# A change to a kernel

A Trainium2 kernel in raw Bass. Each change is traced through the code before it is run; then its result is given, and at the end why.

## The inputs

The reference program's inputs, by name, type and shape:

~~~text
x: float32 [4, 256, 48, 48]
L0_conv_w1: float32 [128, 256, 7, 7]
L0_conv_b1: float32 [128]
L0_conv_w2: float32 [49, 128, 1, 1]
L0_conv_b2: float32 [49]
L0_conv_bn_gamma: float32 [49]
L0_conv_bn_beta: float32 [49]
L0_conv_bn_mean: float32 [49]
L0_conv_bn_var: float32 [49]
L0_ffn_Wr: float32 [256, 8]
L0_ffn_br: float32 [8]
L0_ffn_W1: float32 [8, 256, 512]
L0_ffn_b1: float32 [8, 512]
L0_ffn_W2: float32 [8, 512, 256]
L0_ffn_b2: float32 [8, 256]
L0_ffn_gamma: float32 [256]
L0_ffn_beta: float32 [256]
~~~

## The kernel

This version passes the check below. Parts that the changes do not touch are left out, as marked.

~~~python
from contextlib import ExitStack
import concourse.bass as bass
from concourse import mybir
from concourse.bass import ds
ALU = mybir.AluOpType
ACT = mybir.ActivationFunctionType
# ... lines 7 to 12 stand in the diff
B, C, HH, WW = 4, 256, 48, 48
KS = 7
ROWS = [3, 0, 1, 2, 4, 5, 6]
TAPS = KS * KS
SIDE = HH // 2
IMGS = B * 4
# ... lines 19 to 23 left out
TR = 4
TT = TR * SIDE
NT = SIDE // TR
BI = IMGS // B
MO = 6
TILES = SIDE // MO
# ... lines 30 to 35 left out
V_TURNS = CC * NT // 2
# ... lines 37 to 41 left out
LN_STEPS = 2 * NT + 2
LN_SLOT = {1: 1, 3: 2, 7: 3, 9: 4}
SPLIT_SLOT = {0: 0, 3: 1, 5: 2, 9: 3}
Y_STEPS = 2 + 8 * (PAIRS - 1) + 2
# ... lines 46 to 52 stand in the diff
        self.eng, self.sem, self.base, self.n = eng, sem, run * per, first
    def did(self, ins):
        self.n += 1
        ins.then_inc(self.sem, 1)
    def settle(self):
        after(self.eng, self.sem, self.base + self.n)
    def at(self, n):
        assert self.n == n, (self.n, n)
# ... lines 61 to 75 left out
def toom_tables():
    import numpy as np
    data, taps, back = np.zeros((NP, NP)), np.zeros((NP, KS)), np.zeros(NP)
    for k in range(NP):
        roots = [p for j, p in enumerate(POINTS) if j != k]
# ... lines 81 to 94 left out
def data_table():
# ... lines 96 to 104 left out
    return t.reshape(TT, VCOLS)
# ... lines 106 to 113 left out
TB = BROWS * SIDE
NB = -(-SIDE // BROWS)
# ... lines 116 to 132 left out
ADDED = 2
# ... lines 134 to 140 left out
def spread_table():
    import numpy as np
    g = np.zeros((LO + TAPS, len(EDGE) + 1, GW), np.float16)
    for v, w in enumerate([SIDE // 2] + EDGE):
# ... lines 145 to 149 left out
def mix_phase(nc, xt, w1g, b1, w2, b2, bn_gamma, bn_beta, bn_mean, bn_var, ident_d, spread_d, data_d, tap_d, xs_d, attn_d, ln_d, t_d, stat_d,
              mean, ident, const_loads):
# ... lines 152 to 162 left out
    with ExitStack() as ctx:
        def sb(name, shape, dt):
            return ctx.enter_context(nc.sbuf_tensor(name, shape, dt))
        def ps(name, shape):
            return ctx.enter_context(nc.psum_tensor(name, shape, F32))
        def sem(name):
            return ctx.enter_context(nc.semaphore(name))
        U = sb("U", [P, NP, 2, PIECES, CMID], F16)
        V = sb("V", [P, 2, 2, NP, CC, BI, ROWT], F16)
        xall = sb("xa", [P, XBUFS, NT, C], F32)
        xa = xall[0:TT]
        work = sb("work", [P, 12 * BW + 2 * MAP], F32)
        E = sb("E", [TT, BI, NT * TAPS + EPAD - TAPS], F32)
        xs_all = sb("xs1", [P, 2 * NT * 2 * C], F16)
        xs = xs_all[0:TT, :].rearrange("p (s t a c) -> p s t a c", s=2, t=NT, a=2)
        spare = sb("spare", [1, 1], F32)
        Td = sb("Td", [TT, VCOLS], F32)
        Gt = sb("Gt", [OG * KS, NP * OG], F32)
        st = sb("st", [TT, 2, NT, 6], F32)
        mv = sb("mv", [TT, 2, NT, 2], F32)
        ve = sb("ve", [TT, 2, NT], F32)
        nmean = sb("nmean1", [TT, IMGS, NT], F32)
        sized = sb("sized", [TT, IMGS, NT], F32)
        sizes = sb("sizes", [TT, IMGS, NT], F32)
        order = sb("order", [TT, TT], F32)
        shift = sb("shift1", [TT, 2, NT], F32)
        rstd = sb("rstd", [TT, 2, NT], F32)
        mhalf = sb("mhalf", [TT, NT], F32)
        mx = sb("mx", [TT, BI, NT], F32)
        sm = sb("sm", [TT, BI, NT], F32)
# ... lines 193 to 199 stand in the diff
        sg = sb("sg", [P, PAIRS_OG, 4], F32)
        dg = sb("dg", [OG * KS, 2, OG * KS], F32)
        back_w = sb("back_w", [CMID, 1], F32)
# ... lines 203 to 205 left out
        aTs = work[0:TAPS, 12 * BW:].bitcast(F16).rearrange("p (i a n) -> p i a n", i=2, a=2)
        at = 12 * BW
        ln_rows = work[0:IMGS * NT, at:at + 2 * TT].rearrange("p (w x) -> p w x", w=2)
        at += 2 * TT
# ... lines 210 to 223 left out
        G = Uf[0:LO + TAPS, 0:GW * (len(EDGE) + 1)].rearrange("p (v x) -> p v x", x=GW)
        A, ends = [{}, {}], {2: G_COLS}
        for g, (_, imgs, _) in enumerate(GROUPS):
            homes = ((Vf[0], (0, 0)), (Vf[0], (0, 1)), (Vf[0], (-1, 0)), (Uf, (1, 0)), (Uf, (-1, 1)), (Uf, (1, 1)))
            for k, (flat, part) in enumerate(homes):
                home = (0, 0, 0, 2, 2, 2)[k] if g == 0 else 3
                A[g][part], ends[home] = spread_part(flat if g == 0 else Vf[1], ends.get(home, 0), part[0], imgs)
# ... lines 231 to 236 left out
        XT = 2 * NB * C
        acc = Uf[0:TB, at + 2 * XT:at + 4 * XT].bitcast(F32).rearrange("p (s t c) -> p s t c", s=2, t=NB)
        X_HOMES = [at, at + XT, (NP - 3) * UP, (NP - 2) * UP]
        X = [Uf[0:TB, h:h + XT].rearrange("p (t a c) -> p a t c", a=2, t=NB) for h in X_HOMES]
# ... lines 241 to 253 left out
        pL = ps("pL", [P, 512])
        pA = ps("pA", [P, 2, 512])
        pC = pA[:, 1, :]
        spread_banks = [pV[:, 0, :], pV[:, 1, :], pL]
# ... lines 258 to 268 left out
        uhi_ready = sem("uhi_ready")
        u_ready = sem("u_ready")
        bn_step = sem("bn_step")
# ... lines 272 to 277 stand in the diff
        xlo_split = sem("xlo_split")
        ln_step = sem("ln_step")
        rstd_step = sem("rstd_step1")
# ... lines 281 to 311 left out
        acc_step = sem("acc_step")
# ... lines 313 to 322 left out
        tokens_summed = sem("tokens_summed")
        shifts_summed = sem("shifts_summed")
        mean_step = sem("mean_step")
# ... lines 326 to 329 left out
        ITEMS = [(g, d, h, k) for g, (_, _, slot) in enumerate(GROUPS) for d, h in HHS for k in range(SIDE // slot)]
# ... lines 331 to 339 left out
        def items_of(slots, key, first):
            if key not in slots:
                return range(0)
            at = first + sum(v for k, v in slots.items() if k < key)
# ... lines 344 to 384 left out
        def l_bank(b, i):
            return pV[:, 0, :] if b == B - 1 and i % 2 == 0 else pL
        def a_bank(b, i, h):
            if b < B - 1:
                return pA[:, h, :]
            return (pL, pV[:, 0, :])[h] if i == 2 else (pA[:, 0, :], pV[:, 1, :])[h]
# ... lines 391 to 394 left out
        def map_to(n, hl, h):
# ... lines 396 to 398 left out
            return map_rows(aT[g][hl * LO:hl * LO + TAPS, n - GROUPS[g][0], :], h)
        def map_from(b, i, h):
            if h == 0:
                return a_bank(b, i, 0)[0:TAPS, 0:(NB - 1) * TB].rearrange("p (t r w) -> p t r w", t=NB - 1, w=SIDE)
            return a_bank(b, i, 1)[0:TAPS, 0:TL].rearrange("p (r w) -> p r w", w=SIDE)
        def sizes_of(b, numbers):
            return numbers[:, BI * (b - 1):BI * b if b < B - 1 else IMGS, :].rearrange("p n t -> p (n t)")
        def sizes_bank(b):
            return pL[0:TT, 304:304 + BI * NT * (1 if b < B - 1 else 2)]
# ... lines 408 to 411 left out
        def _(sp):
            def load_x(n):
# ... lines 414 to 417 left out
                src = xt[n * PIX:(n + 1) * PIX, :].rearrange("(t p) c -> p t c", p=TT)
                sp.dma_start(xa[:, s], src).then_inc(x_loaded[s], 16)
            def store_xs(n):
                sp.wait_ge(xlo_split, n + 1)
                dst = xs_d[n * PIX:(n + 1) * PIX].rearrange("(t p) a c -> p t (a c)", p=TT)
# ... lines 423 to 430 left out
            sp.dma_start(ident[:, :], ident_d).then_inc(id_loaded, 16)
# ... lines 432 to 437 left out
            for k, v in enumerate((b2, bn_gamma, bn_beta, bn_mean, bn_var)):
                sp.dma_start(bnp[:, k:k + 1], v).then_inc(par_loaded, 16)
# ... lines 440 to 463 left out
            sp.dma_start(ln_d.rearrange("w (r p) -> r w p", p=TT), ln_rows).then_inc(ln_stored, 16)
# ... lines 465 to 467 left out
            for hl in range(2):
                sp.dma_start(aT[0][hl * LO:hl * LO + TAPS, 0:FILED, :],
# ... lines 470 to 491 left out
        def _(pool):
            nc.gpsimd.memset(mhalf[:, :], -0.5).then_inc(set_up, 1)
            nc.gpsimd.memset(ones[:, :], 1.0).then_inc(set_up, 1)
            nc.gpsimd.memset(E[:, :, NT * TAPS:], 0.0).then_inc(set_up, 1)
            pool.wait_ge(set_up, POOL_SET)
            def rsqrt(n):
# ... lines 498 to 507 left out
                nc.gpsimd.tensor_tensor(sized[:, n], sized[:, n], ones[0:TT, 0:NT], ALU.add).then_inc(size_step, 1)
# ... lines 509 to 513 left out
            nc.gpsimd.tensor_tensor(bnp[:, 6:7], bnp[:, 5:6], mhalf[0:TAPS, 0:1], ALU.pow).then_inc(bn_rstd, 1)
# ... lines 515 to 526 left out
            def clear(g, part):
                nc.gpsimd.memset(A[g][part][:, :, :, 0:(BROWS - R) * SIDE], 0.0).then_inc(a_zeroed, 1)
# ... lines 529 to 548 left out
        def _(act):
            def normalise_x(n):
                act.wait_ge(rstd_step, 2 * (n + 1))
                for t in range(NT):
# ... lines 553 to 561 left out
            def v_high(m):
# ... lines 563 to 566 left out
                nc.scalar.copy(v_out(0, m), v_in(m)).then_inc(vhi_ready, 1)
            def u_high(u):
                act.wait_ge(u_turned, u + 1)
                nc.scalar.copy(u_out(0, u), u_in(u)).then_inc(uhi_ready, 1)
# ... lines 571 to 582 left out
            def exp(b, i):
                act.wait_ge(sm_step, shifted(b, i))
                nc.scalar.activation(E[:, i, 0:NT * TAPS], E[:, i, 0:NT * TAPS], ACT.Exp).then_inc(exp_ready, 1)
            def a_high(b, i):
                n = BI * b + i
                if n == 0:
                    act.wait_ge(map_pads, 1)
                if n < FILED and n >= 2:
                    act.wait_ge(at_stored[n % 2], 16 * (n // 2))
                if n >= FILED:
                    act.wait_ge(maps_cleared, 1 if n < EARLY else 2)
                for h in range(2):
                    act.wait_ge(aT_ready, 2 * n + h + 1)
                    nc.scalar.copy(map_to(n, 0, h), map_from(b, i, h)).then_inc(ahi_ready, 1)
            def x_high(n):
# ... lines 598 to 600 left out
                nc.scalar.copy(xs[:, n % 2, :, 0, :], xa[:, n % XBUFS]).then_inc(xhi_split, 1)
            def evict(n):
# ... lines 603 to 605 left out
                if n >= TSB:
                    act.wait_ge(t_stored[n % TSB], 32 * (n // TSB))
                    act.wait_ge(t_step, (n - TSB + 1) * T_STEPS)
                    if n - TSB < ADDED * BI:
                        act.wait_ge(tokens_summed, n - TSB + 1)
                    else:
                        act.wait_ge(acc_step, NB * (n - TSB - ADDED * BI + 1))
                for t in range(NB):
                    rows, at = rows_of(t), t * IMGS + n
                    if t % 2 == 0:
                        act.wait_ge(o_ready, T_SUMS * n + t // 2 + 1)
                    nc.scalar.activation(ts_[n % TSB][0:rows, t, :], pM[0:rows, (T_SUMS * n + t // 2) % OBANKS, t % 2 * C:(t % 2 + 1) * C],
                                         ACT.Identity, bias=lnT[0:rows, 1, at:at + 1], scale=lnT[0:rows, 0, at:at + 1]).then_inc(t_made, 1)
# ... lines 619 to 622 left out
            def store_stats(b):
                act.wait_ge(stats_taken, b + 1)
                rows = stat_d[2 * b:2 * b + 2, :].rearrange("w (i x) -> (w i) x", i=BI)
                act.dma_start(rows[:, 0:(NB - 1) * TB].rearrange("q (t p) -> t q p", p=TB),
                              sT[0:(NB - 1) * 2 * BI, b % 2, :]).then_inc(stats_stored[b % 2], 16)
                act.dma_start(rows[:, (NB - 1) * TB:], sT[(NB - 1) * 2 * BI:, b % 2, 0:TL]).then_inc(stats_stored[b % 2], 16)
            def spread_high(items):
                for u in items:
# ... lines 631 to 637 left out
                    nc.scalar.copy(spread_to(0, u), spread_from(u)).then_inc(ahi_spread, 1)
# ... lines 639 to 644 left out
            for pair in range(PAIRS_OG):
# ... lines 646 to 651 left out
                    if j == NORM_AT and pair + 2 <= BI:
                        normalise_x(pair + 2)
                    if j == XHI_AT:
                        x_high(pair)
# ... lines 656 to 668 stand in the diff
                    if k % 2 == 1 and k // 2 < PAIRS:
                        copy_m(b, k // 2)
                    if LN_SLOT.get(k - 1) is not None and BI * (b + 1) + LN_SLOT[k - 1] < IMGS:
                        normalise_x(BI * (b + 1) + LN_SLOT[k - 1])
                    if b < B - 1:
                        v_high(m + 1)
                        if k in SPLIT_SLOT:
# ... lines 676 to 683 stand in the diff
                        spread_high(early_items(k, 0))
                        if k < NP - 1:
                            spread_high(early_items(k, 1))
# ... lines 687 to 689 left out
            for n in range(IMGS):
# ... lines 691 to 693 left out
                if n in TURN_AT:
                    a_high(B - 1, TURN_AT[n])
# ... lines 696 to 701 left out
        def _(dve):
            tt, stt = nc.vector.tensor_tensor, nc.vector.scalar_tensor_tensor
            Et = E[:, :, 0:NT * TAPS].rearrange("p i (t k) -> p i t k", k=TAPS)
            def ln(n):
                i = n % 2
                s = Steps(dve, ln_step, n, LN_STEPS)
                dve.wait_ge(x_loaded[n % XBUFS], 16 * (n // XBUFS + 1))
                for t in range(NT):
                    s.did(nc.vector.bn_stats(st[:, i, t, :], xa[:, n % XBUFS, t, :]))
                s.settle()
                carry(nc, spare[0:1, 0:1])
                for t in range(NT):
                    s.did(nc.vector.bn_aggr(mv[:, i, t, :], st[:, i, t, :]))
                s.settle()
                after(dve, size_step, 2 * n - 2)
                s.did(nc.vector.tensor_scalar(ve[:, i, :], mv[:, i, :, 1], 1e-6, None, ALU.add))
                s.did(nc.vector.tensor_scalar(nmean[:, n, :], mv[:, i, :, 0], -1.0, None, ALU.mult))
                s.at(LN_STEPS)
            def v_low(m):
                dve.wait_ge(vhi_ready, m + 1)
                tt(v_out(1, m), v_in(m), v_out(0, m), ALU.subtract).then_inc(vlo_ready, 1)
            def u_low(u):
                dve.wait_ge(uhi_ready, u + 1)
                tt(u_out(1, u), u_in(u), u_out(0, u), ALU.subtract).then_inc(u_ready, 1)
            def tap_scale(pair):
                if pair == 0:
                    dve.wait_ge(id_loaded, 16)
                for a in range(2):
                    dve.wait_ge(mag_ready, 2 * pair + a + 1)
                    nc.vector.tensor_scalar(dg[:, a, :], ident[0:OG * KS, 0:OG * KS], mags[:, 2 * pair + a:2 * pair + a + 1], None,
                                            ALU.mult).then_inc(mags_spread, 1)
                s = Steps(dve, sig_step, pair, SIG_STEPS)
                t, mine = sg[:, pair], slice(2 * pair * OG, 2 * (pair + 1) * OG)
                dve.wait_ge(bound_ready, pair + 1)
                s.did(nc.vector.tensor_reduce(t[:, 0:1], pM[:, 2, 0:2 * OG * KS], AX.X, ALU.max))
                s.settle()
                s.did(nc.vector.tensor_scalar(t[:, 0:1], t[:, 0:1], 2.0 ** -100, 2.0 ** 100, ALU.max, ALU.min))
                s.settle()
                s.did(nc.vector.tensor_scalar(t[:, 1:2].bitcast(U32), t[:, 0:1].bitcast(U32), 0x7F800000, None,
                                              ALU.bitwise_and))
                s.settle()
                s.did(nc.vector.tensor_scalar(t[:, 2:3], t[:, 1:2], 2.0 ** -TAP_BITS, None, ALU.mult))
                s.settle()
                s.did(nc.vector.reciprocal(t[:, 3:4], t[:, 2:3]))
                s.settle()
# ... lines 747 to 756 left out
            def y_points(b, p, between=()):
                s = Steps(dve, y_step, b, Y_STEPS, 0 if p == 0 else 8 * p - 6)
# ... lines 759 to 761 left out
                s.did(stt(sd[:, p % 2, 0, :], m, BACK[2 * p + 1], msb[:, p % 2, :], ALU.mult, ALU.add))
                s.did(stt(sd[:, p % 2, 1, :], m, -BACK[2 * p + 1], msb[:, p % 2, :], ALU.mult, ALU.add))
# ... lines 764 to 766 left out
                s.settle()
                if p == 1:
                    after(dve, logits_ready, BI * b)
                    for o in range(MO):
                        s.did(stt(y[o], tiles_of(sd[:, 1, o % 2, :]), a ** o, tiles_of(sd[:, 0, o % 2, :]),
                                  ALU.mult, ALU.add))
                else:
                    for o in range(MO):
                        s.did(stt(y[o], tiles_of(sd[:, p % 2, o % 2, :]), a ** o, y[o], ALU.mult, ALU.add))
            def y_end(b, which):
                s = Steps(dve, y_step, b, Y_STEPS, Y_STEPS - 2 + which)
                s.settle()
# ... lines 779 to 781 left out
                s.did(stt(y[o], m, BACK[k], y[o], ALU.mult, ALU.add))
            def shift_logits(b, i):
                s = Steps(dve, sm_step, b, SM_STEPS, shifted(b, i) - b * SM_STEPS - 3)
                L = l_bank(b, i)[0:TT, 0:NT * TAPS].rearrange("p (t k) -> p t k", t=NT)
                dve.wait_ge(logits_ready, BI * b + i + 1)
                s.did(nc.vector.tensor_reduce(mx[:, i, :], L, AX.X, ALU.max))
                s.settle()
                s.did(nc.vector.tensor_scalar(mx[:, i, :], mx[:, i, :], 0.0, None, ALU.max))
                s.settle()
                after(dve, aT_ready, 2 * (BI * (b - 1) + i + 1))
                s.did(stt(Et[:, i], L, 0.0, mx[:, i, :, None].broadcast_to([TT, NT, TAPS]),
                          ALU.max, ALU.subtract))
                s.at(shifted(b, i) - b * SM_STEPS)
            def normalise(b, i):
                n = BI * b + i
                s = Steps(dve, sm_step, b, SM_STEPS, normed(b, i) - b * SM_STEPS - 7)
# ... lines 798 to 800 left out
                s.did(nc.vector.tensor_reduce(sm[:, i, :], Et[:, i], AX.X, ALU.add))
                s.settle()
                s.did(stt(sm[:, i, :], sm[:, i, :], 1.0 / ATT_SCALE, sizes[:, n, :], ALU.mult, ALU.mult))
                s.settle()
                s.did(nc.vector.reciprocal(sm[:, i, :], sm[:, i, :]))
                s.settle()
                s.did(tt(Et[:, i], Et[:, i], sm[:, i, :, None].broadcast_to([TT, NT, TAPS]), ALU.mult))
                s.settle()
                centre = Et[:, i, :, CENTRE]
                s.did(stt(centre, mx[:, i, :], -ATT_SCALE, centre, ALU.mult, ALU.add))
                s.settle()
                s.did(nc.vector.tensor_scalar(centre, centre, ATT_SCALE, None, ALU.add))
                s.at(normed(b, i) - b * SM_STEPS)
            def a_low(b, i):
                n = BI * b + i
                for h in range(2):
                    dve.wait_ge(ahi_ready, 2 * n + h + 1)
                    tt(map_to(n, 1, h), map_from(b, i, h), map_to(n, 0, h), ALU.subtract).then_inc(alo_ready, 1)
            def x_low(n):
                dve.wait_ge(xhi_split, n + 1)
                tt(xs[:, n % 2, :, 1, :], xa[:, n % XBUFS], xs[:, n % 2, :, 0, :], ALU.subtract).then_inc(xlo_split, 1)
            def statistics(n):
                s = Steps(dve, t_step, n, T_STEPS)
                for t in range(NB):
                    rows = rows_of(t)
                    dve.wait_ge(t_made, NB * n + t + 1)
                    s.did(nc.vector.bn_stats(st2[0:rows, t, :], ts_[n % TSB][0:rows, t, :]))
                s.settle()
                for t in range(NB):
                    rows = rows_of(t)
                    s.did(nc.vector.bn_aggr(mv2[0:rows, t, :], st2[0:rows, t, :]))
                s.settle()
                after(dve, rstd_step2, 2 * n)
                s.did(nc.vector.tensor_scalar(ve2[:, :], mv2[:, :, 1], 1e-5, None, ALU.add))
                s.did(nc.vector.tensor_scalar(nmean2[:, :], mv2[:, :, 0], -1.0, None, ALU.mult))
                s.at(T_STEPS)
            def accumulate(n):
                b, i = n // BI, n % BI
                s = Steps(dve, acc_step, n - ADDED * BI, NB)
                s.settle()
                dve.wait_ge(rstd_step2, 2 * n + 1)
                if n == ADDED * BI:
                    dve.wait_ge(m_ready, NP * B)
                for t in range(NB):
                    rows = rows_of(t)
                    to, t_, r = acc[0:rows, b - ADDED, t, :], ts_[n % TSB][0:rows, t, :], rs[0:rows, b, t, 0, i:i + 1]
                    if i == 0:
                        s.did(nc.vector.tensor_scalar(to, t_, r, None, ALU.mult))
                    else:
                        s.did(stt(to, t_, r, to, ALU.mult, ALU.add))
                s.at(NB)
# ... lines 852 to 854 left out
            def take_ln():
# ... lines 856 to 858 left out
                for w, factor in enumerate((1.0 / ATT_SCALE, -1.0)):
                    nc.vector.tensor_scalar(ln_rows[:, w], pV[0:IMGS * NT, 0, w * TT:(w + 1) * TT], factor, None,
# ... lines 861 to 871 left out
                nc.vector.tensor_copy(sT[:, b % 2, :], pA[0:NB * 2 * BI, 0, 0:TB]).then_inc(stats_taken, 1)
            def spread_low(items):
                for u in items:
# ... lines 875 to 880 stand in the diff
                v_low(j)
            tap_scale(0)
            for pair in range(PAIRS_OG):
# ... lines 884 to 893 left out
                if pair == 0:
                    dve.wait_ge(par_loaded, 16 * 7)
                    s = Steps(dve, bn_step, 0, BN_STEPS)
                    s.did(nc.vector.tensor_scalar(bnp[:, 5:6], bnp[:, 4:5], 1e-5, None, ALU.add))
                    s.did(tt(bnp[:, 0:1], bnp[:, 0:1], bnp[:, 3:4], ALU.subtract))
                    dve.wait_ge(bn_rstd, 1)
                    s.did(tt(bnp[:, 7:8], bnp[:, 6:7], bnp[:, 1:2], ALU.mult))
# ... lines 901 to 912 stand in the diff
                        nc.vector.tensor_copy(order[:, :].rearrange("p (r o t) -> p r o t", r=TR, o=MO),
                                              ident[0:TT, 0:TT].rearrange("p (r t o) -> p r o t", r=TR, o=MO)).then_inc(order_made, 1)
                    if b > 0 and k == 0:
# ... lines 916 to 920 left out
                    first = early_items(k, 0) if b == B - 1 else ()
                    if b == B - 1 and 1 <= k <= BI:
                        shift_logits(b - 1, k - 1)
                    if k % 2 == 0 and k > 0:
                        y_points(b, k // 2 - 1, first)
# ... lines 926 to 931 left out
                    if LN_SLOT.get(k) is not None and BI * (b + 1) + LN_SLOT[k] < IMGS:
                        ln(BI * (b + 1) + LN_SLOT[k])
                    if b < B - 1:
# ... lines 935 to 942 stand in the diff
                        if 2 <= k < 2 + BI:
                            a_low(b - 1, k - 2)
                        if k % 2:
                            spread_low(first)
# ... lines 947 to 949 left out
            spread_low(early_items(NP - 1, 1))
            nc.vector.memset(mv2[96:TB, NB - 1, :], 0.0).then_inc(pads_set, 1)
            dve.wait_ge(pads_set, 1)
# ... lines 953 to 960 stand in the diff
                    a_low(B - 1, TURN_AT[n])
                if n < BI:
# ... lines 963 to 984 stand in the diff
                n, c, g = v_place(m)
                if m % V_TURNS == 0:
                    pe.wait_ge(xn_ready, n + 1)
# ... lines 988 to 1008 left out
            def bound(pair):
                pe.wait_ge(mags_spread, 2 * (pair + 1))
                nc.tensor.matmul(pM[:, 2, 0:2 * OG * KS], ones[0:OG * KS, :], dg[:, :, :].rearrange("p a n -> p (a n)"),
                                 start=True, stop=True).then_inc(bound_ready, 1)
            def product(b, k, piece, hi_u, hi_v, start, stop):
                c, d = piece // KS, ROWS[piece % KS] - KS // 2
                first, end = TILES * max(0, -d), TILES * min(SIDE, SIDE - d)
                out = pM[:, (NP * b + k) % 3, 0:BW].rearrange("p (i n) -> p i n", i=BI)
                return nc.tensor.matmul(out[:, :, first:end], U[:, k, hi_u, piece, :],
                                        V[:, b % 2, hi_v, k, c, :, first + TILES * d:end + TILES * d],
# ... lines 1019 to 1040 left out
            def logits(b, i):
# ... lines 1042 to 1044 left out
                if i == 0 and b > 0:
                    pe.wait_ge(sm_step, shifted(b - 1, BI - 1))
                elif i > 0 and b < B - 1:
                    pe.wait_ge(sm_step, shifted(b, i - 1))
# ... lines 1049 to 1055 stand in the diff
                    last = nc.tensor.matmul(L[:, t * TAPS:(t + 1) * TAPS], ydata[:, at:at + TT], w2T[:, :],
                                            start=False, stop=(t == NT - 1))
                last.then_inc(logits_ready, 1)
            def turn_a(b, i):
# ... lines 1060 to 1067 left out
                for h, strips in enumerate((range(NT - 1), range(NT - 1, NT))):
                    for t in strips:
                        at = t * TAPS
                        last = nc.tensor.transpose(a_bank(b, i, h)[0:EPAD, t % (NT - 1) * TT:(t % (NT - 1) + 1) * TT],
                                                   E[:, i, at:at + EPAD], ident[0:TT, 0:TT])
# ... lines 1073 to 1078 left out
            for pair in range(PAIRS_OG):
                for j in range(U_PAIR):
                    turn_u(U_PAIR * pair + j)
                    if j < V_TURNS and pair + 1 < BI:
                        turn_v(V_TURNS * (pair + 1) + j)
                    if j == SCALE_AT and pair + 1 < PAIRS_OG:
                        bound(pair + 1)
# ... lines 1086 to 1093 stand in the diff
                (_, imgs, slot), (block_0, nb) = GROUPS[g], blocks_of(d, h)
                if u >= SBANKS:
                    pe.wait_ge(alo_spread, u - SBANKS + 1)
                for w in range(k * slot, (k + 1) * slot):
# ... lines 1098 to 1100 left out
                    first = (h * SIDE + w % MO * TILES + w // MO) * NB + block_0
                    last = nc.tensor.matmul(spread_banks[u % SBANKS][:, o:o + imgs * nb], G[:, v, at:at + P],
                                            aT[g][0:LO + TAPS, :, first:first + nb], start=True, stop=True)
                last.then_inc(spread, 1)
            def attend(n):
                pe.wait_ge(x_back[n % XB], 32 * (n // XB + 1))
                g = 0 if n < EARLY else 1
                for u in range(T_SUMS):
# ... lines 1109 to 1111 left out
                    for t in range(2 * u, min(2 * u + 2, NB)):
                        terms = [(d, a, x) for d in (0, -1, 1) if 0 <= t + d < NB
                                 for a, x in ((0, 0), (0, 1), (1, 0))]
                        for k, (d, a, x) in enumerate(terms):
                            ki, ko = rows_of(t + d), rows_of(t) if d >= 0 else R * SIDE
                            last = nc.tensor.matmul(
                                pM[0:ko, (T_SUMS * n + u) % OBANKS, (t % 2) * C:(t % 2 + 1) * C],
                                A[g][d, a][0:ki, n - GROUPS[g][0], t if d >= 0 else t - 1, 0:ko], X[n % XB][0:ki, x, t + d, :],
                                start=(k == 0), stop=(k == len(terms) - 1))
                    last.then_inc(o_ready, 1)
            def turn_stats(b):
# ... lines 1123 to 1125 left out
                nc.tensor.transpose(pA[0:NB * 2 * BI, 0, 0:TB], rs[:, b].rearrange("p t w i -> p (t w i)"),
                                    ident[0:TB, 0:TB]).then_inc(stats_turned, 1)
            def sum_tokens(n):
                pe.wait_ge(rstd_step2, 2 * (n + 1))
                for c in range(CC):
                    at = c * IMGS + n
                    for t in range(NB):
                        rows = rows_of(t)
                        last = nc.tensor.matmul(pC[:, at:at + 1], ts_[n % TSB][0:rows, t, c * P:(c + 1) * P],
                                                rs[0:rows, n // BI, t, 0, n % BI:n % BI + 1],
# ... lines 1136 to 1142 stand in the diff
                        rows = rows_of(t)
                        last = nc.tensor.matmul(pC[:, at:at + 1], acc[0:rows, b - ADDED, t, c * P:(c + 1) * P], ones[0:rows, 0:1],
                                                start=(t == 0), stop=(t == NB - 1))
                last.then_inc(tokens_summed, 1)
# ... lines 1147 to 1150 left out
            def turn_ln():
                pe.wait_ge(size_step, 2 * IMGS)
                pe.wait_ge(vlo_ready, V_TURNS * IMGS)
                for w, numbers in enumerate((sized, nmean)):
                    last = nc.tensor.transpose(pV[0:IMGS * NT, 0, w * TT:(w + 1) * TT], numbers[:, :, :].rearrange("p n t -> p (n t)"),
                                               ident[0:TT, 0:TT])
                last.then_inc(ln_turned, 1)
            def turn_ln_back():
                pe.wait_ge(ln_loaded, 48)
                for w in range(2):
                    at = w * NB * IMGS
                    nc.tensor.transpose(pV[0:TB, 1, at:at + (NB - 1) * IMGS], ln_whole[:, w], ident[0:(NB - 1) * IMGS, 0:(NB - 1) * IMGS])
                    last = nc.tensor.transpose(pV[0:TL, 1, at + (NB - 1) * IMGS:at + NB * IMGS], ln_short[:, w], ident[0:IMGS, 0:IMGS])
                last.then_inc(ln_back, 1)
            def sum_shifts(b):
                pe.wait_ge(rstd_step2, 2 * BI * (b + 1))
                at = SHIFTS + NB * BI * b
                nc.tensor.matmul(pC[:, at:at + NB * BI].rearrange("p (t i) -> p t i", t=NB), ones[0:TB, :], rs[:, b, :, 1, :],
# ... lines 1169 to 1199 left out
            for n in range(IMGS):
# ... lines 1201 to 1205 left out
                if 0 < n <= ADDED * BI:
                    sum_tokens(n - 1)
                if n == ADDED * BI + BI + 2:
                    sum_added(ADDED)
# ... lines 1210 to 1214 left out
                    spread_taps(u)
                if n in STATS_AT:
                    turn_stats(STATS_AT[n])
# ... lines 1218 to 1223 stand in the diff
FB = FH // P
CAPACITY = float(-(-N * 5 // (4 * EXPERTS)))
CT = 3
CN = CT * P
# ... lines 1228 to 1242 left out
def ffn_phase(nc, mean, consts, t_d, stat_d, ew1, eb1, ew2, eb2, gamma, beta, out):
    ident, wrs, brs = consts
    with ExitStack() as ctx:
        def sb(name, shape, dt):
            return ctx.enter_context(nc.sbuf_tensor(name, shape, dt))
        def sem(name):
            return ctx.enter_context(nc.semaphore(name))
        ones = sb("ones3", [P, P], F32)
# ... lines 1251 to 1328 left out
        def bounds(b, part):
            bank = pY[:, CT - 1, 448:] if part and is_first(b) else pT[:, 0, 448:]
# ... lines 1331 to 1333 left out
        def _(sp):
            def load_chunk(b, m):
# ... lines 1336 to 1339 left out
                rows = ds(n * CN, CN)
                sp.dma_start(tk[:, s], t_d[rows, :].rearrange("(t p) c -> p t c", p=P)).then_inc(tk_loaded[s], 16)
# ... lines 1342 to 1349 left out
            def load_experts(b):
# ... lines 1351 to 1355 left out
                for k, e in enumerate(chosen):
                    sp.dma_start(w1r[:, k], ew1[ds(e, 1)].rearrange("e (c p) f -> p (e c) f", p=P)
                                 ).then_inc(w1_loaded[k], 16)
                for k, e in enumerate(chosen):
                    sp.dma_start(b1r[:, k], ew_b(eb1, e)).then_inc(b_loaded, 16)
                    sp.dma_start(b2r[:, k], eb2[ds(e, 1), :].broadcast_to([P, C])).then_inc(b_loaded, 16)
                for k, e in enumerate(chosen):
# ... lines 1363 to 1370 left out
            sp.dma_start(bet[:, :], beta.broadcast_to([P, C])).then_inc(gb_loaded, 16)
            sp.dma_start(gam[:, :], gamma.broadcast_to([P, C])).then_inc(gb_loaded, 16)
# ... lines 1373 to 1387 left out
        def _(pool):
            nc.gpsimd.memset(ones[:, :], 1.0).then_inc(c_set, 1)
# ... lines 1390 to 1392 left out
            def add_beta(b, m):
# ... lines 1394 to 1397 left out
                nc.gpsimd.tensor_tensor(tb[:, s], tk[:, m % TBUFS], bet[:, None, :].broadcast_to([P, CT, C]),
                                        ALU.add).then_inc(bias_added, 1)
# ... lines 1400 to 1495 left out
        def _(dve):
            tt, stt = nc.vector.tensor_tensor, nc.vector.scalar_tensor_tensor
            s = Steps(dve, r_step, 0, R_STEPS)
            def do(ins):
                s.did(ins)
                s.settle()
            def softmax_shift(src, dst, col):
                do(nc.vector.tensor_reduce(rc[:, col:col + 1], src, AX.X, ALU.max))
                do(nc.vector.tensor_scalar(dst, src, rc[:, col:col + 1], None, ALU.subtract))
            def softmax_divide(src, dst, col):
                do(nc.vector.tensor_reduce(rc[:, col:col + 1], src, AX.X, ALU.add))
# ... lines 1507 to 1516 left out
            do(tt(r[:, 6, :], r[:, 5, :], r[:, 4, :], ALU.mult))
# ... lines 1518 to 1522 left out
            do(tt(rc[:, 4:5], r[:, 0, 1:2], r[:, 0, 0:1], ALU.subtract))
            dve.wait_ge(r_exp, 3)
            do(nc.vector.tensor_scalar(rc[:, 6:7], rc[:, 5:6], 1.0, None, ALU.add))
            do(nc.vector.reciprocal(wv[:, 0:1], rc[:, 6:7]))
            do(tt(wv[:, 1:2], rc[:, 5:6], wv[:, 0:1], ALU.mult))
            do(tt(wdiag[:, :, :], ident[0:B, 0:B, None].broadcast_to([B, B, TOPK]),
                  wv[:, None, :].broadcast_to([B, B, TOPK]), ALU.mult))
# ... lines 1530 to 1533 left out
            def largest(dst, src):
                return nc.vector.tensor_reduce(dst, src, AX.X, ALU.max, apply_absolute_value=True)
# ... lines 1536 to 1550 left out
            def powers(s, b, at, n, down):
                s.did(nc.vector.tensor_scalar(scale_of(b, at, n), scale_of(b, at, n), 2.0 ** -60, 2.0 ** 60, ALU.max, ALU.min))
                s.settle()
                s.did(nc.vector.tensor_scalar(scale_of(b, at, n).bitcast(U32), scale_of(b, at, n).bitcast(U32), 0x7F800000, None,
                                              ALU.bitwise_and))
                s.settle()
                s.did(nc.vector.tensor_scalar(scale_of(b, at, n), scale_of(b, at, n), 1.0 / TOP, None, ALU.mult))
                s.settle()
                s.did(nc.vector.reciprocal(scale_of(b, down, n), scale_of(b, at, n)))
            def scales_1(b):
                s = Steps(dve, sc_step, b, SC_STEPS)
                dve.wait_ge(bound_ready, 2 * b + 1)
                found = bounds(b, 0)
                s.did(nc.vector.tensor_reduce(scale_of(b, V1), found[:, 0:TOPK], AX.X, ALU.max))
                s.settle()
                s.did(stt(scale_of(b, HB), scale_of(b, V1), 2.0 * C, found[:, TOPK:TOPK + 1], ALU.mult, ALU.add))
                s.settle()
                s.did(nc.vector.tensor_scalar(scale_of(b, HB), scale_of(b, HB), 1.0, None, ALU.max))
                s.settle()
# ... lines 1570 to 1572 left out
            def scales_2(b):
                s = Steps(dve, sc_step, b, SC_STEPS, SC1_STEPS)
                dve.wait_ge(bound_ready, 2 * b + 2)
                s.did(nc.vector.tensor_reduce(scale_of(b, V2), bounds(b, 1), AX.X, ALU.max))
                s.settle()
                powers(s, b, V2, 1, W2_UP)
                s.settle()
                s.did(tt(scale_of(b, Y_DOWN), scale_of(b, V2), scale_of(b, HB), ALU.mult))
# ... lines 1581 to 1583 left out
                s.settle()
            def split_w1(b):
                for k in range(TOPK):
                    dve.wait_ge(w1hi_ready, TOPK * b + k + 1)
                    stt(w1l[:, k], w1r[:, k], scale_of(b, W1_UP), w1h[:, k], ALU.mult, ALU.subtract).then_inc(w1_step, 1)
                s = Steps(dve, bias_step, b, 3)
# ... lines 1590 to 1609 left out
            def split_w2(b):
                for k in range(TOPK):
                    dve.wait_ge(w2hi_ready, 2 * b + k + 1)
                    stt(w2l[:, k], w2r[:, k], wvs[:, ds(TOPK * b + k, 1)], w2h[:, k],
                        ALU.mult, ALU.subtract).then_inc(w2_step, 1)
            def take_x(b, m):
                n, sl = CHUNKS * b + m, m % 2
                dve.wait_ge(xh_ready, n + 1)
                stt(xl[:, sl], pT[:, :, 0:CN], X_SCALE, xh[:, sl], ALU.mult, ALU.subtract).then_inc(xl_ready, 1)
            def split_hidden(b, m, blocks):
                n, sl = CHUNKS * b + m, m % 2
                for j in blocks:
                    dve.wait_ge(gh_ready, JB * n + j + 1)
                    stt(gl[:, sl, j, :], gf[:, (JB * m + j) % GBUFS, :], scale_of(b, G_UP), gh[:, sl, j, :],
                        ALU.mult, ALU.subtract).then_inc(g_step, 1)
            def sum_up(b, m):
# ... lines 1626 to 1628 left out
                def add(t):
# ... lines 1630 to 1702 left out
        def _(pe):
# ... lines 1704 to 1730 left out
            def bound(b, part):
                pe.wait_ge(max_step, MAXES * b + (TOPK + 1) * (part + 1))
# ... lines 1733 to 1781 left out
def program(nc, xt, w1g, b1, w2, b2, bn_gamma, bn_beta, bn_mean, bn_var, wr, br, ew1, eb1, ew2, eb2,
# ... lines 1783 to 1787 left out
    stat_d = nc.dram_tensor("stat_scratch", (2 * B, SB), F32, kind="Internal").ap()
    with ExitStack() as ctx:
        def sb(name, shape):
            return ctx.enter_context(nc.sbuf_tensor(name, shape, F32))
        mean = sb("mean", [P, CC * B])
        consts = ident, wrs, brs = sb("ident", [P, P]), sb("wrs", [P, CC, EXPERTS]), sb("brs", [1, EXPERTS])
# ... lines 1794 to 1837 left out
~~~

## The check

Each version is built for the chip and then run in the instruction-level simulator with its race detector on. The run must end, and the outputs must be finite and agree with the reference within bounds. A version can fail by a data race, a semaphore race, a deadlock, NaN or inf, wrong values, a read of memory that it has not written, or a refusal by the build. The simulator fills memory that was never written with NaN and refuses most reads of bytes that still belong to an earlier tile.

## Change 1, to the kernel above

~~~diff
--- before.py
+++ after.py
@@ -7,6 +7,7 @@
 F32 = mybir.dt.float32
 F32R = mybir.dt.float32r
 F16 = mybir.dt.float16
+BF16 = mybir.dt.bfloat16
 U32 = mybir.dt.uint32
 AX = mybir.AxisListType
 P = 128
@@ -46,7 +47,8 @@
 SHIFTED, NORMED, SM_STEPS = (3, 6, 16, 26), (13, 23, 33, 40), 40
 SM_EACH = 10
 CENTRE = TAPS // 2
-BN_STEPS = 5
+BN_STEPS = 6
+THIRDS = (0, 64, 96)
 SIG_STEPS = 7
 class Steps:
     def __init__(self, eng, sem, run, per, first=0):
@@ -193,7 +195,9 @@
         w2s = E[0:TAPS, 0, 0:CMID]
         w2T = sb("w2T", [CMID, TAPS], F32)
         bnp = sb("bnp", [TAPS, 8], F32)
-        brow = sb("brow", [1, NT, TAPS], F32)
+        bias_rows = sb("bias_rows", [P, NT, TAPS], BF16)
+        bias_ones = sb("bias_ones", [P, TT], BF16)
+        bsplit = sb("bsplit", [P, TAPS], F32)
         ones = sb("ones", [P, P], F32)
         b1s = sb("b1s", [CMID, 1], F32)
         mags = sb("mags", [OG * KS, OGS], F32)
@@ -272,6 +276,7 @@
         bn_rstd = sem("bn_rstd")
         w2_turned = sem("w2_turned")
         w2_ready = sem("w2_ready")
+        bias_split = sem("bias_split")
         x_loaded = [sem(f"x_loaded{s}") for s in range(XBUFS)]
         xs_stored = [sem(f"xs_stored{s}") for s in range(2)]
         xhi_split = sem("xhi_split")
@@ -656,13 +661,13 @@
                 if pair == 1:
                     act.wait_ge(w2_turned, 2)
                     nc.scalar.copy(w2T[:, :], pL[:, 0:TAPS]).then_inc(w2_ready, 1)
-                    nc.scalar.copy(brow[:, :, :], pL[0:1, None, P:P + TAPS].broadcast_to([1, NT, TAPS])
-                                   ).then_inc(w2_ready, 1)
             for b in range(B):
                 for k in range(NP):
                     m = V_TURNS * BI * (b + 1) + 2 * k
                     if b < B - 1:
                         v_high(m)
+                    if 0 < b < B - 1 and 4 <= k < 4 + BI:
+                        a_high(b - 1, k - 4)
                     if b > 0 and k == 0:
                         for i in range(BI):
                             relu(b - 1, i)
@@ -676,8 +681,6 @@
                             x_high(BI * (b + 1) + SPLIT_SLOT[k])
                     if b > 0 and 1 <= k <= BI:
                         exp(b - 1, k - 1)
-                    if 0 < b < B - 1 and 4 <= k < 4 + BI:
-                        a_high(b - 1, k - 4)
                     if b == B - 1:
                         if 2 <= k < 2 + BI:
                             a_high(b - 1, k - 2)
@@ -875,6 +878,21 @@
                     dve.wait_ge(ahi_spread, u + 1)
                     nc.vector.tensor_tensor(spread_to(1, u), spread_from(u), spread_to(0, u),
                                             ALU.subtract).then_inc(alo_spread, 1)
+            def split_bias():
+                s = Steps(dve, bias_split, 0, 1)
+                dve.wait_ge(w2_turned, 2)
+                found = pL[:, P:P + TAPS]
+                s.did(nc.vector.memset(bias_ones[0:64], 1.0 / 64))
+                s.did(nc.vector.memset(bias_ones[64:P], 1.0 / 32))
+                for k, first in enumerate(THIRDS):
+                    rows = slice(first, P)
+                    part = (found if k == 0 else bsplit)[rows]
+                    s.did(nc.vector.tensor_copy(bias_rows[rows], part[:, None, :].broadcast_to([P - first, NT, TAPS])))
+                    s.settle()
+                    if k < 2:
+                        left = slice(THIRDS[k + 1], P)
+                        s.did(tt(bsplit[left], (found if k == 0 else bsplit)[left], bias_rows[left, 0, :], ALU.subtract))
+                        s.settle()
             ln(0)
             ln(1)
             for j in range(V_TURNS):
@@ -901,12 +919,18 @@
                     s.settle()
                     s.did(nc.vector.tensor_scalar(w2s, w2s, bnp[:, 7:8], None, ALU.mult))
                     s.did(stt(bnp[:, 0:1], bnp[:, 0:1], bnp[:, 7:8], bnp[:, 2:3], ALU.mult, ALU.add))
+                    s.settle()
+                    s.did(nc.vector.tensor_scalar(w2T[0:TAPS, :], ident[0:TAPS, 0:TAPS], bnp[:, 0:1], None, ALU.mult))
                     s.at(BN_STEPS)
+                if pair == 1:
+                    split_bias()
             for b in range(B):
                 for k in range(NP):
                     m = V_TURNS * BI * (b + 1) + 2 * k
                     if b < B - 1:
                         v_low(m)
+                    if 0 < b < B - 1 and 4 <= k < 4 + BI:
+                        a_low(b - 1, k - 4)
                     if k == 0 and b > 0:
                         y_end(b - 1, 1)
                     if b == 0 and k == 1:
@@ -935,8 +959,6 @@
                         v_low(m + 1)
                         if k in SPLIT_SLOT:
                             x_low(BI * (b + 1) + SPLIT_SLOT[k])
-                    if 0 < b < B - 1 and 4 <= k < 4 + BI:
-                        a_low(b - 1, k - 4)
                     if b == B - 1:
                         if 1 <= k <= BI:
                             normalise(b - 1, k - 1)
@@ -953,8 +975,10 @@
             for n in range(IMGS):
                 if 1 <= n <= BI:
                     normalise(B - 1, n - 1)
+                if n == IMGS - 1:
+                    accumulate(n - 1)
                 statistics(n)
-                if n > ADDED * BI:
+                if ADDED * BI < n < IMGS - 1:
                     accumulate(n - 1)
                 spread_low(late_items(n))
                 if n in TURN_AT:
@@ -963,22 +987,22 @@
                     shift_logits(B - 1, n)
                 if n in STATS_AT:
                     take_stats(STATS_AT[n])
-            accumulate(IMGS - 1)
             take_stats(B - 1)
             means = mean[:, :].rearrange("p (c b) -> p c b", c=CC)
-            dve.wait_ge(tokens_summed, ADDED * BI + B - ADDED)
+            dve.wait_ge(tokens_summed, ADDED * BI + B - ADDED + 1)
             dve.wait_ge(shifts_summed, B)
             summed = pC[:, 0:CC * IMGS].rearrange("p (c b i) -> p c b i", c=CC, i=BI)
             nc.vector.tensor_reduce(means[:, :, 0:ADDED], summed[:, :, 0:ADDED], AX.X, ALU.add).then_inc(mean_step, 1)
-            nc.vector.tensor_copy(means[:, :, ADDED:], summed[:, :, ADDED:, 0]).then_inc(mean_step, 1)
+            nc.vector.tensor_copy(means[:, :, ADDED:B - 1], summed[:, :, ADDED:B - 1, 0]).then_inc(mean_step, 1)
+            nc.vector.tensor_reduce(means[:, :, B - 1], summed[:, :, B - 1, 0:BI:BI - 1], AX.X, ALU.add).then_inc(mean_step, 1)
             nc.vector.tensor_reduce(shifts, pC[:, SHIFTS:SHIFTS + NB * IMGS].rearrange("p (b x) -> p b x", b=B),
                                     AX.X, ALU.add).then_inc(mean_step, 1)
-            dve.wait_ge(mean_step, 3)
+            dve.wait_ge(mean_step, 4)
             nc.vector.tensor_tensor(means, means, shifts[:, None, :].broadcast_to([P, CC, B]),
                                     ALU.add).then_inc(mean_step, 1)
-            dve.wait_ge(mean_step, 4)
+            dve.wait_ge(mean_step, 5)
             nc.vector.tensor_scalar(mean[:, :], mean[:, :], 1.0 / SB, None, ALU.mult).then_inc(mean_step, 1)
-            dve.wait_ge(mean_step, 5)
+            dve.wait_ge(mean_step, 6)
         @block.tensor
         def _(pe):
             def turn_v(m):
@@ -1049,7 +1073,7 @@
                 elif i > 1:
                     pe.wait_ge(sm_step, shifted(b, i - 2))
                 L = l_bank(b, i)[0:TT, 0:NT * TAPS]
-                nc.tensor.matmul(L, ones[0:1, 0:TT], brow[:, :, :].rearrange("p t k -> p (t k)"),
+                nc.tensor.matmul(L, bias_ones[:, :], bias_rows[:, :, :].rearrange("p t k -> p (t k)"),
                                  start=True, stop=False)
                 for t in range(NT):
                     at = i * PIX + t * TT
@@ -1086,8 +1110,10 @@
                 if pair == 0:
                     pe.wait_ge(bn_step, BN_STEPS)
                     nc.tensor.transpose(pL[:, 0:TAPS], w2s, ident[0:TAPS, 0:TAPS]).then_inc(w2_turned, 1)
-                    nc.tensor.transpose(pL[0:1, P:P + TAPS], bnp[:, 0:1], ident[0:TAPS, 0:TAPS]).then_inc(w2_turned, 1)
-            pe.wait_ge(w2_ready, 2)
+                    nc.tensor.matmul(pL[0:P, P:P + TAPS], ones[0:TAPS, 0:P], w2T[0:TAPS, :],
+                                     start=True, stop=True).then_inc(w2_turned, 1)
+            pe.wait_ge(w2_ready, 1)
+            pe.wait_ge(bias_split, 7)
             pe.wait_ge(u_ready, U_TURNS)
             def spread_taps(u):
                 g, d, h, k = ITEMS[u]
@@ -1136,7 +1162,7 @@
                                                 start=(t == 0), stop=(t == NB - 1))
                 last.then_inc(tokens_summed, 1)
             def sum_added(b):
-                pe.wait_ge(acc_step, NB * BI * (b - ADDED + 1))
+                pe.wait_ge(acc_step, NB * (min(BI * (b + 1), IMGS - 1) - ADDED * BI))
                 for c in range(CC):
                     at = c * IMGS + BI * b
                     for t in range(NB):
@@ -1218,6 +1244,7 @@
                 if n > BI and n % BI == 2:
                     sum_shifts(n // BI - 1)
             sum_added(B - 1)
+            sum_tokens(IMGS - 1)
             sum_shifts(B - 1)
             turn_stats(B - 1)
 EXPERTS, TOPK, FH = 8, 2, 512
~~~

### Trace

1. Hunks in order.
   - BF16 is named. BN_STEPS goes 5 to 6, and THIRDS = (0, 64, 96) is new.
   - `brow` leaves; `bias_rows` and `bias_ones` (bf16) and `bsplit` (fp32) arrive, with semaphore `bias_split`.
   - ACT: the copy of pL to `brow` leaves. `a_high(b - 1, k - 4)` moves ahead, to just after `v_high(m)`.
   - DVE: `split_bias` is new and runs at pair 1. The BN chain gains a write of `w2T[0:TAPS]`. `a_low` moves to just after `v_low(m)`. `accumulate(14)` precedes `statistics(15)`, and accumulate(15) leaves. The mean tail is recounted.
   - PE: the bias matmul of `logits` takes bf16 operands. The bias transpose becomes a matmul with `ones`. The waits become w2_ready 1 and bias_split 7. `sum_added` has a new count, and `sum_tokens(IMGS - 1)` is added.

2. Space. `brow` took 6*49*4 = 1176 bytes per partition. The new tensors take 588 + 192 + 196 = 976. SBUF use shrinks. One semaphore more; the total is in lines left out.

3. BN chain. Steps: add, subtract, mult into bnp 7, mult of w2s, stt into bnp 0, then settle and `w2T[0:TAPS, :]` = ident * bnp[:, 0:1]. That makes six, and `s.at(BN_STEPS)` holds. The settle orders bnp 0 before its read. `ident` was awaited by `dve.wait_ge(id_loaded, 16)` in tap_scale(0). The result is a 49x49 diagonal of the bias.

4. Bias matmul. The stationary operand `ones[0:49, 0:128]` and moving operand `w2T[0:49, :]` give out[p, n] = bias[n] on 128 partitions. Who orders `ones`? Pool waits `set_up, POOL_SET` before the pow that raises bn_rstd; DVE waits bn_rstd; PE waits bn_step 6. Closed.
   Does start=True in pL destroy the transpose in columns 0 to 48? The Trainium skill's PSUM page says first_mm clears bits, not data, and no accumulation follows there. It does not.

5. Reuse of `w2T`. ACT overwrites it after `act.wait_ge(w2_turned, 2)`, the completion of the matmul that read it. Its DVE write precedes through bn_step. Closed.

6. `split_bias` by hand. The memsets are steps 1 and 2.
   - k=0: copy of found to rows 0..127 (3), settle; bsplit[64:] = found - high (4), settle.
   - k=1: copy of bsplit to rows 64..127 (5), settle; bsplit[96:] -= rows[96:, 0] (6), settle.
   - k=2: copy to rows 96..127 (7).
   - Seven agrees with `pe.wait_ge(bias_split, 7)`. Each overlapping write follows a settle.
   - Rows 0..63 hold the high part, 64..95 the middle, 96..127 the low. The weights 64*(1/64), 32*(1/32) and 32*(1/32) are all 1 and exact in bf16, so the product sums to the bias with about 24 bits.
   - Every row of both operands is written. No bsplit row is read before it is written: the k=1 copy reads 64.., written at step 4.

7. Operand legality. Subtractions take at most one PSUM input (found), and outputs are in SBUF. Starts 0, 64 and 96 with 128, 64 and 32 partitions are quadrant starts. The logits matmul has K=128, M=96 and N=294 on bf16 pairs into fp32 PSUM; the following fp32 matmuls accumulate in fp32.

8. Do ACT and DVE meet in bank pL? ACT reads pL[:, 0:49] and DVE reads pL[:, 128:177], both after w2_turned 2, and no printed line orders the two reads. The PSUM page counts read against read in one bank and quadrant as a collision when simultaneous.
   DVE reaches its read only after pair 1's earlier work and two memsets; the u_low loop itself lies in lines left out. ACT's copy comes at its own pair-1 end. The byte ranges are disjoint and nothing is written, so no stale data can arise by memory ordering. Whether the check reports two reads is not shown. This stays a risk. Against a writer the bank is safe: PE waits w2_ready 1 and bias_split 7 before logits.

9. Moved a_high and a_low, at b=1, k=4. ACT runs v_high(m), then waits aT_ready 1 and 2 from turn_a(0, 0). The wait lines of `turn_a` are left out; it needs at least the normalised E, sm_step 13, and by SHIFTED and NORMED that precedes shift 3. Could v_low(m + 1), now later on DVE, be needed first by PE? That rests on PE's order in lines left out. On both engines the pair follows v_*(m) alike, and ahi_ready still precedes each alo_ready. No printed line forms a cycle. At k=7 the same holds for i=3: norm 3 ends at 40, its place left out. The last batch B-1 is unchanged.

10. Accumulation. n = 9..14 runs accumulate(8..13); n = 15 runs accumulate(14) before statistics(15). It waits rstd_step2 29, reachable from statistics(14). Total acc steps are 7*NB. `sum_added(2)` waits NB*(12-8) = 4*NB; `sum_added(3)` waits NB*(15-8) = 7*NB. Both are met. Evict waits on acc_step only for n - TSB, below 15.

11. `sum_tokens(15)` waits rstd_step2 32, which follows statistics(15), which waited for t_made, so `ts_` and `rs` are complete. It writes columns 15 and 31; sum_added(3) wrote 12 and 28. tokens_summed reaches 8 + 2 + 1 = 11, the awaited number.

12. Mean tail. For batch 3, the slice 0:4:3 picks i = 0 and 3, columns 12 and 15: images 12 to 14, plus 15. Batch 2 copies column 8. mean_step goes 4, 5, 6 with matching waits. `turn_stats` uses pA bank 0, while pC is bank 1.

13. Weighing. All counts, shapes and values close. The riskiest new access is DVE's read of pL beside ACT's read in step 8; against writers it is closed by `pe.wait_ge(bias_split, 7)`. The PE order for the moved turns is the second risk. The forecast is a pass, with a bank conflict as the likeliest alternative.

Verdict before the run: it passes the check (chance of passing: 66 in 100).

### Result

The version failed with a data race.

~~~text
PsumBankConflict: PSUM bank conflict (core 0): DVE READ(pL) and the earlier Activation READ(pL) both use PSUM bank 5, partitions 0-31, and nothing orders them: the earlier instruction is Activation instruction #65 and engine DVE is only synchronized with Activation instructions through #64.
Prior Instruction I-581 : ACT TensorCopy wait:S[w2_turned]>=2 out=[dt.float32@w2T_set:[[49, 128], [1, 49]]] in=[dt.float32@pL_set:[[512, 128], [1, 49]]]  update:S[w2_ready]++1
Current Instruction I-1676 : DVE TensorCopy out=[dt.bfloat16@bias_rows_set:[[294, 128], [1, 294]]] in=[dt.float32@pL_set+128:[[512, 128], [0, 6], [1, 49]]]  update:S[bias_split]++1
~~~

## Trying a fix

Step 8 left this fault open as a risk: in bank 5, ACT's I-581 reads pL columns 0 to 48 and DVE's I-1676 reads from column 128, both behind w2_turned 2 only. DVE's read must instead wait for ACT's copy, which w2_ready 1 signals.

~~~diff
--- before.py
+++ after.py
@@ -881,5 +881,5 @@
             def split_bias():
                 s = Steps(dve, bias_split, 0, 1)
-                dve.wait_ge(w2_turned, 2)
+                dve.wait_ge(w2_ready, 1)
                 found = pL[:, P:P + TAPS]
                 s.did(nc.vector.memset(bias_ones[0:64], 1.0 / 64))
~~~

ACT raises w2_ready when its copy completes, and that copy waited for w2_turned 2, so DVE's two reads of `found` follow both the PE writes and ACT's read. Counts and space stay as they were. The new risk is a cycle if ACT's pair-1 work needs a DVE step placed after `split_bias`; the end-of-pair placement makes that unlikely. The moved turns of step 9 remain the other risk. Chance of passing: 86 in 100.

The patched version passed the check.

The run confirms that waiting for `w2_ready` 1 cures the conflict and that the version ends with correct values; it was not run on a chip. PE's write still precedes DVE's reads, through ACT's own wait. The two memsets, which read no PSUM, now wait for ACT's copy too, so their possible overlap with it is given up. The forecast's "end-of-pair placement" rested partly on left-out lines.

## Why change 1 failed

Two engines may not read one PSUM bank and quadrant at once, even in disjoint columns, as the Trainium skill's PSUM page states. Before the change ACT made both reads, for `w2T` and `brow`, in turn on one engine.

A chip is exposed too: that page reports colliding readers mostly getting wrong data. Whether these two copies would overlap in time there was not run.

The trace in hindsight. Step 8 reached the exact pair and wrote that "no printed line orders the two reads", yet left it as a risk because "Whether the check reports two reads is not shown". The page cited in that same step already counts reads against reads, so the missing order should have decided the forecast.

Step 8 also argued from time, that DVE arrives after earlier work and two memsets. Elapsed work is not a semaphore. Its remark that disjoint bytes and no writer leave no stale data missed the page's measurement that colliding readers mostly get wrong data.

Step 13 named this read the riskiest new access and still ranked a pass above an unordered pair. Its second risk, the PE order for the moved turns, did not show: the patched version keeps those moves and passed.

To carry over. Wherever two engines access one PSUM bank and quadrant, as when a change moves one of two reads to another engine, check that a completion wait orders the accesses, even for reads of disjoint columns. A common wait on the producer does not order the readers against each other.
